# Start-up ordering on the Pool engine around the fill of the ones rows in the stacked K operand, in a raw-semaphore pipelined transformer layer

A Trainium2 kernel in raw Bass, reviewed for correctness before it was run.

## The reference

~~~python
import numpy as np
import jax
import jax.numpy as jnp
def _softmax(x, axis=-1):
    return jax.nn.softmax(x, axis=axis)
def _gelu(x):
    return jax.nn.gelu(x, approximate=True)
def _silu(x):
    return jax.nn.silu(x)
def _sigmoid(x):
    return jax.nn.sigmoid(x)
def _layernorm(x, axis=-1, eps=1e-5):
    m = jnp.mean(x, axis=axis, keepdims=True)
    v = jnp.var(x, axis=axis, keepdims=True)
    return (x - m) / jnp.sqrt(v + eps)
def _scatter_add(tgt, idx, src, axis=0):
    return tgt.at[idx].add(src)
def _segment_sum(src, seg, n):
    return jax.ops.segment_sum(src, seg, n)
kernel_name = 'mk_conv_seq_d1_conv_nhwc128_465bcd'
def setup_inputs(seed: int = 0):
    np.random.seed(seed)
    _w = jnp.asarray
    def _rec_inputs():
        import jax
        import jax.numpy as jnp
        _gk = jax.random.key(seed)
        x = -0.0003929 + 0.9999 * jax.random.normal(jax.random.fold_in(_gk, 1), (16, 64, 128, 128), jnp.float32)
        return x
    x = _rec_inputs()
    def _L0_conv_setup():
        import jax, jax.numpy as jnp
        import numpy as np
        B, R, K, M = (16, 64, 128, 128)
        H, D = (8, 16)
        FF = 512
        EPS = 1e-05
        def _layernorm(x, g, b):
            mu = jnp.mean(x, axis=-1, keepdims=True)
            var = jnp.mean(jnp.square(x - mu), axis=-1, keepdims=True)
            return (x - mu) * jax.lax.rsqrt(var + EPS) * g + b
        key = jax.random.key(seed)
        ks = jax.random.split(key, 16)
        s = 1.0 / np.sqrt(M)
        sf = 1.0 / np.sqrt(FF)
        return {'route': jax.random.normal(ks[0], (B, R, K, M), dtype=jnp.float32), 'wq': jax.random.uniform(ks[1], (M, M), jnp.float32, -s, s), 'bq': jax.random.uniform(ks[2], (M,), jnp.float32, -s, s), 'wk': jax.random.uniform(ks[3], (M, M), jnp.float32, -s, s), 'bk': jax.random.uniform(ks[4], (M,), jnp.float32, -s, s), 'wv': jax.random.uniform(ks[5], (M, M), jnp.float32, -s, s), 'bv': jax.random.uniform(ks[6], (M,), jnp.float32, -s, s), 'wo': jax.random.uniform(ks[7], (M, M), jnp.float32, -s, s), 'bo': jax.random.uniform(ks[8], (M,), jnp.float32, -s, s), 'w1': jax.random.uniform(ks[9], (M, FF), jnp.float32, -s, s), 'b1': jax.random.uniform(ks[10], (FF,), jnp.float32, -s, s), 'w2': jax.random.uniform(ks[11], (FF, M), jnp.float32, -sf, sf), 'b2': jax.random.uniform(ks[12], (M,), jnp.float32, -sf, sf), 'ln1_g': jnp.ones((M,), jnp.float32), 'ln1_b': jnp.zeros((M,), jnp.float32), 'ln2_g': jnp.ones((M,), jnp.float32), 'ln2_b': jnp.zeros((M,), jnp.float32)}
    _L0_conv_all = _L0_conv_setup()
    _L0_conv_in = {k: v for k, v in _L0_conv_all.items() if k in ('wq', 'bq', 'wk', 'bk', 'wv', 'bv', 'wo', 'bo', 'w1', 'b1', 'w2', 'b2', 'ln1_g', 'ln1_b', 'ln2_g', 'ln2_b', )}
    del _L0_conv_all
    return {
        "x": x,
        "L0_conv_wq": _L0_conv_in["wq"],
        "L0_conv_bq": _L0_conv_in["bq"],
        "L0_conv_wk": _L0_conv_in["wk"],
        "L0_conv_bk": _L0_conv_in["bk"],
        "L0_conv_wv": _L0_conv_in["wv"],
        "L0_conv_bv": _L0_conv_in["bv"],
        "L0_conv_wo": _L0_conv_in["wo"],
        "L0_conv_bo": _L0_conv_in["bo"],
        "L0_conv_w1": _L0_conv_in["w1"],
        "L0_conv_b1": _L0_conv_in["b1"],
        "L0_conv_w2": _L0_conv_in["w2"],
        "L0_conv_b2": _L0_conv_in["b2"],
        "L0_conv_ln1_g": _L0_conv_in["ln1_g"],
        "L0_conv_ln1_b": _L0_conv_in["ln1_b"],
        "L0_conv_ln2_g": _L0_conv_in["ln2_g"],
        "L0_conv_ln2_b": _L0_conv_in["ln2_b"],
    }
def reference(x, L0_conv_wq, L0_conv_bq, L0_conv_wk, L0_conv_bk, L0_conv_wv, L0_conv_bv, L0_conv_wo, L0_conv_bo, L0_conv_w1, L0_conv_b1, L0_conv_w2, L0_conv_b2, L0_conv_ln1_g, L0_conv_ln1_b, L0_conv_ln2_g, L0_conv_ln2_b):
    import jax
    import jax.numpy as jnp
    def _L0_conv_ref(route, wq, bq, wk, bk, wv, bv, wo, bo, w1, b1, w2, b2, ln1_g, ln1_b, ln2_g, ln2_b):
        import jax, jax.numpy as jnp
        import numpy as np
        B, R, K, M = (16, 64, 128, 128)
        H, D = (8, 16)
        FF = 512
        EPS = 1e-05
        def _layernorm(x, g, b):
            mu = jnp.mean(x, axis=-1, keepdims=True)
            var = jnp.mean(jnp.square(x - mu), axis=-1, keepdims=True)
            return (x - mu) * jax.lax.rsqrt(var + EPS) * g + b
        b_, r_, k_, m_ = route.shape
        q = (route @ wq + bq).reshape(b_, r_, k_, H, D)
        k = (route @ wk + bk).reshape(b_, r_, k_, H, D)
        v = (route @ wv + bv).reshape(b_, r_, k_, H, D)
        scores = jnp.einsum('brkhd,brnhd->brknh', q, k) / D ** 0.5
        attn = jax.nn.softmax(scores, axis=3)
        out = jnp.einsum('brknh,brnhd->brkhd', attn, v).reshape(b_, r_, k_, m_)
        out = out @ wo + bo
        x = _layernorm(route + out, ln1_g, ln1_b)
        ff = jax.nn.relu(x @ w1 + b1) @ w2 + b2
        return _layernorm(x + ff, ln2_g, ln2_b)
    def _gn(v, G=32, eps=1e-5):
        B_, H_, W_, C_ = v.shape
        g = v.reshape(B_, H_, W_, G, C_ // G)
        m = jnp.mean(g, axis=(1, 2, 4), keepdims=True)
        s = jnp.var(g, axis=(1, 2, 4), keepdims=True)
        return ((g - m) / jnp.sqrt(s + eps)).reshape(v.shape)
    def _ln_c(v, eps=1e-6):
        m = jnp.mean(v, axis=-1, keepdims=True)
        s = jnp.var(v, axis=-1, keepdims=True)
        return (v - m) / jnp.sqrt(s + eps)
    def _ln_t(v, eps=1e-5):
        m = jnp.mean(v, axis=-1, keepdims=True)
        s = jnp.var(v, axis=-1, keepdims=True)
        return (v - m) / jnp.sqrt(s + eps)
    def _to_tokens(v):
        B_, H_, W_, C_ = v.shape
        return v.reshape(B_, H_ * W_, C_)
    def _from_tokens(t, like):
        return t.reshape(like.shape)
    x = _L0_conv_ref(x, L0_conv_wq, L0_conv_bq, L0_conv_wk, L0_conv_bk, L0_conv_wv, L0_conv_bv, L0_conv_wo, L0_conv_bo, L0_conv_w1, L0_conv_b1, L0_conv_w2, L0_conv_b2, L0_conv_ln1_g, L0_conv_ln1_b, L0_conv_ln2_g, L0_conv_ln2_b)
    return x
_drawn_inputs = setup_inputs
def setup_inputs(seed=0):
    import zlib
    import numpy as np
    out = dict(_drawn_inputs(seed))
    spreads = {'L0_conv_ln1_g': (1.0, 0.2),
     'L0_conv_ln1_b': (0.0, 0.1),
     'L0_conv_ln2_g': (1.0, 0.2),
     'L0_conv_ln2_b': (0.0, 0.1)}
    factors = {'L0_conv_wq': 3.992,
     'L0_conv_bq': 8.0,
     'L0_conv_wk': 3.997,
     'L0_conv_bk': 8.0,
     'L0_conv_b1': 2.85}
    for name, (base, spread) in spreads.items():
        noise = np.random.default_rng([zlib.crc32(name.encode()), seed]).standard_normal(out[name].shape)
        drawn = base * np.exp(spread * noise) if base else spread * noise
        out[name] = jnp.asarray(drawn.astype(out[name].dtype))
    for name, factor in factors.items():
        out[name] = (out[name] * factor).astype(out[name].dtype)
    return out
~~~

## The kernel before

This version failed with a data race:

~~~text
RaceCondition: Serialization hazard (Pool instruction with Q7 core 6 writing SBUF partitions 96-111 then Pool instruction with Q7 core 0 writing SBUF partitions 96-111): the earlier instruction is Pool instruction #15 and engine Pool is only synchronized with Pool instructions through #13 when the current instruction issues; two Q7 cores both reading, or both writing, the same 16 SBUF partitions at the same time can corrupt data and hang the Pool engine (seen on trn2 hardware). Make the Pool engine wait for the earlier instruction's completion before it issues the current one.
Earlier instruction:
I-2108 :  PL TensorTensor wait:S[mid_split]>=2 out=[dt.bfloat16@parts_set+2560:[[6144, 128], [1, 512]]] in=[dt.float32@rest_sb_set+512:[[1024, 128], [1, 512]], dt.bfloat16@parts_set+2048:[[6144, 128], [1, 512]]] op=AluOpType.subtract  update:S[lo_split]++1
Current instruction:
I-2110 :  PL Memset wait:S[xT_joined]>=1 out=[dt.bfloat16@stack_set+3166208:[[32768, 3], [8192, 2], [1, 4096]]] mode=Const constant=16256  update:S[stack_ones_set]++1
~~~

~~~python
import concourse.bass as bass
from concourse import mybir
from contextlib import ExitStack
F32 = mybir.dt.float32
BF16 = mybir.dt.bfloat16
F32R = mybir.dt.float32r
ALU = mybir.AluOpType
ACT = mybir.ActivationFunctionType
AX = mybir.AxisListType
P = 128
H, D = 8, 16
SEQS = 4
T = SEQS * P
FF = 512
FC = FF // P
HU = 4
VW = 32
EPS = 1e-5
HI, MID, LO = range(3)
REST = 1
Q_PARTS = (HI, HI, HI, MID, MID, LO)
K_PARTS = (HI, MID, LO, HI, MID, HI)
PROD = len(Q_PARTS) * D
STACK_DMAS = 2 * len(Q_PARTS)
MAXROWS = 3
UNROLL = 48
LEAD = 8
DMA = 16
def build(nc, x, wq, bq, wk, bk, wv, bv, wo, bo, w1, b1, w2, b2, g1, be1, g2, be2, out):
    n_seq = x.shape[0] * x.shape[1]
    G = n_seq // SEQS
    LAST = LEAD + (G - LEAD) // UNROLL * UNROLL
    assert UNROLL % 4 == 0 and LEAD < LAST < G
    x_g = x.rearrange("b r k m -> (b r) k m").rearrange("(g s) k m -> g k s m", s=SEQS)
    out_g = out.rearrange("b r k m -> (b r) k m").rearrange("(g s) k m -> g k s m", s=SEQS)
    with ExitStack() as ctx:
        def sb(name, shape, dt=F32):
            return ctx.enter_context(nc.sbuf_tensor(name, shape, dt))
        def sem(name):
            return ctx.enter_context(nc.semaphore(name))
        wq_in, wk_in = sb("wq_in", [P, H, D]), sb("wk_in", [P, H, D])
        wq_parts, wk_parts = sb("wq_parts", [P, 2, P], F32R), sb("wk_parts", [P, 2, P], F32R)
        wv_sb, wo_sb = sb("wv_sb", [P, P]), sb("wo_sb", [P, P])
        w1_sb, w2_sb = sb("w1_sb", [P, FF]), sb("w2_sb", [P, FC, P])
        w1g_sb, w1_parts = sb("w1g_sb", [P, FF]), sb("w1_parts", [P, 2, FF], F32R)
        bq_col, bk_col, bv_col, g1_col, be1_col = (sb(n, [P, 1]) for n in ("bq_col", "bk_col", "bv_col", "g1_col", "be1_col"))
        b1_col = sb("b1_col", [P, FC])
        bo_row, b2_row = sb("bo_row", [P, SEQS, P]), sb("b2_row", [P, SEQS, P])
        be1_row, g1_row = sb("be1_row", [P, SEQS, P]), sb("g1_row", [P, SEQS, P])
        g2_row, be2_row = sb("g2_row", [P, SEQS, P]), sb("be2_row", [P, SEQS, P])
        bv_wide, ident = sb("bv_wide", [P, P]), sb("ident", [P, P])
        minus_half, minus_one, eps_sb = (sb(n, [P, SEQS]) for n in ("minus_half", "minus_one", "eps_sb"))
        pause = sb("pause", [P, 1])
        x_sb = sb("x_sb", [P, 2, SEQS, P])
        xb_sb = sb("xb_sb", [P, 4, SEQS, P])
        xT_sb, xT_parts = sb("xT_sb", [P, T]), sb("xT_parts", [P, 2, T], F32R)
        parts = sb("parts", [P, 2, 6, T], BF16)
        rest_sb = sb("rest_sb", [P, 2, T])
        stack = sb("stack", [PROD + MAXROWS, 4, 2, H, T], BF16)
        v_ones = sb("v_ones", [P, 4, SEQS, H, VW])
        max_sb = sb("max_sb", [P, 2, H, SEQS])
        max_parts = sb("max_parts", [H * SEQS, MAXROWS, P], BF16)
        prob_sb = sb("prob_sb", [P, 2, H * P])
        ob_sb = sb("ob_sb", [P, 2, HU * P])
        recip = sb("recip", [P, 2, 4 * HU])
        o_sb = sb("o_sb", [P, T])
        onT_sb = sb("onT_sb", [P, T])
        z_sb, n_sb, x1_sb = sb("z_sb", [P, SEQS, P]), sb("n_sb", [P, SEQS, P]), sb("x1_sb", [P, SEQS, P])
        x1g_sb = sb("x1g_sb", [P, SEQS, P])
        nT_parts = sb("nT_parts", [P, 2, T], F32R)
        h_sb = sb("h_sb", [P, FC, T])
        y_sb, m_sb, mg_sb = sb("y_sb", [P, SEQS, P]), sb("m_sb", [P, SEQS, P]), sb("mg_sb", [P, SEQS, P])
        out_sb = sb("out_sb", [P, 2, SEQS, P])
        st1, mv1, ve1, rs1, minus_m1, shift1 = sb("st1", [P, SEQS, 6]), sb("mv1", [P, SEQS, 2]), sb("ve1", [P, SEQS]), *(sb(n, [P, SEQS]) for n in ("rs1", "minus_m1", "shift1"))
        st2, mv2, ve2, rs2, minus_m2, shift2 = sb("st2", [P, SEQS, 6]), sb("mv2", [P, SEQS, 2]), sb("ve2", [P, SEQS]), *(sb(n, [P, SEQS]) for n in ("rs2", "minus_m2", "shift2"))
        s_ps, sT_ps = (ctx.enter_context(nc.psum_tensor(n, [P, H * P], F32)) for n in ("s_ps", "sT_ps"))
        oT_ps, A, B, C = (ctx.enter_context(nc.psum_tensor(n, [P, T], F32)) for n in ("oT_ps", "bankA", "bankB", "bankC"))
        qk_loaded, qk_made, consts_loaded = sem("qk_loaded"), sem("qk_made"), sem("consts_loaded")
        ident_zero, ident_set, consts_set = sem("ident_zero"), sem("ident_set"), sem("consts_set")
        stack_ones_set = sem("stack_ones_set")
        bv_wide_set, w_products_done, consts_made = sem("bv_wide_set"), sem("w_products_done"), sem("consts_made")
        w1g_set, w_hi_set = sem("w1g_set"), sem("w_hi_set")
        x_loaded = [sem("x_loaded0"), sem("x_loaded1")]
        stack_loaded = [sem("stack_loaded0"), sem("stack_loaded1")]
        max_rows_loaded = sem("max_rows_loaded")
        out_stored = [sem("out_stored0"), sem("out_stored1")]
        xT_done, q_done, k_done, v_done = sem("xT_done"), sem("q_done"), sem("k_done"), sem("v_done")
        s_done, maxT_done, sT_done, pv_done = sem("s_done"), sem("maxT_done"), sem("sT_done"), sem("pv_done")
        wo_done = sem("wo_done")
        nT_done, f1_done, f2_done = sem("nT_done"), sem("f1_done"), sem("f2_done")
        xT_hi, hi_split, v_copied, exp_done = sem("xT_hi"), sem("hi_split"), sem("v_copied"), sem("exp_done")
        nT_hi, h_ready = sem("nT_hi"), sem("h_ready")
        oT_turned, onT_made = sem("oT_turned"), sem("onT_made")
        n_done, m_done = sem("n_done"), sem("m_done")
        rest_made, mid_split, max_done, nT_lo, xT_lo = sem("rest_made"), sem("mid_split"), sem("max_done"), sem("nT_lo"), sem("xT_lo")
        max_hi, max_rest_made, max_mid, max_parts_made = sem("max_hi"), sem("max_rest_made"), sem("max_mid"), sem("max_parts_made")
        recip_made, o_normed = sem("recip_made"), sem("o_normed")
        z_done, st1_done, mv1_done = sem("z_done"), sem("st1_done"), sem("mv1_done")
        y_done, st2_done, mv2_done = sem("y_done"), sem("st2_done"), sem("mv2_done")
        xb_done, lo_split, ve1_done, rs1_done = sem("xb_done"), sem("lo_split"), sem("ve1_done"), sem("rs1_done")
        x1g_done, x1_done, ve2_done, rs2_done = sem("x1g_done"), sem("x1_done"), sem("ve2_done"), sem("rs2_done")
        shift1_done, shift2_done = sem("shift1_done"), sem("shift2_done")
        xT_joined, mg_done, out_ready = sem("xT_joined"), sem("mg_done"), sem("out_ready")
        def live(t, r, lag):
            return not isinstance(t, int) or 0 <= r - lag < G
        def upto(t, r, lag, per=1, plus=0):
            plus += per * (r - lag)
            if isinstance(t, int):
                return min(plus, per * G) if plus > 0 else None
            return t * per + plus if plus else t * per
        def upto_dma(t, r, lag, before=0, per=DMA):
            plus = per * ((r - lag) // 2 + 1 - before)
            if isinstance(t, int):
                return plus if plus > 0 else None
            return t * (per // 2) + plus if plus else t * (per // 2)
        def scored(w):
            return (1, 0) if w == 3 else (2, w + 1)
        def attended(w):
            return (4, w + 2) if w < 2 else (3, w - 2)
        def iterate(eng, step, begin, first, last, lags):
            for r in range(begin, first):
                step(0, r)
            with eng.Fori(first, last - UNROLL + 1, UNROLL) as t:
                for r in range(UNROLL):
                    step(t, r)
            for r in range(last, G + lags):
                step(0, r)
        N_QK, N_CONST, N_SET, N_MADE = 5, 11 + 2 * H, 4, 4
        block = ctx.enter_context(nc.Block())
        @block.sync
        def _(sp):
            def row(v):
                return v.rearrange("(a b m) -> a b m", a=1, b=1).broadcast_to([P, SEQS, P])
            def col(v):
                return v.rearrange("(p a) -> p a", a=1)
            def by_feature(v):
                return v.rearrange("(h d a) -> d h a", h=H, a=1)
            sp.dma_start(x_sb[:, 0], x_g[0]).then_inc(x_loaded[0], DMA)
            for dst, src in ((wq_in[:].rearrange("p h d -> p (h d)"), wq), (wk_in[:].rearrange("p h d -> p (h d)"), wk), (wv_sb[:], wv),
                             (bq_col[:], by_feature(bq)), (bk_col[:], by_feature(bk))):
                sp.dma_start(dst, src, allow_slow_non_contiguous=True).then_inc(qk_loaded, DMA)
            for dst, src in ((w1_sb[:], w1),
                             (w2_sb[:], w2.rearrange("(c p) m -> p c m", p=P)),
                             (g1_col[:], col(g1)), (be1_col[:], col(be1)),
                             (b1_col[:], b1.rearrange("(c p) -> p c", p=P)),
                             (bo_row[:], row(bo)), (b2_row[:], row(b2)), (be1_row[:], row(be1)),
                             (g1_row[:], row(g1)), (g2_row[:], row(g2)), (be2_row[:], row(be2))):
                sp.dma_start(dst, src, allow_slow_non_contiguous=True).then_inc(consts_loaded, DMA)
            for h in range(H):
                at = (h % HU) * VW + (h // HU) * D
                sp.dma_start(wo_sb[at:at + D], wo[h * D:(h + 1) * D]).then_inc(consts_loaded, DMA)
                sp.dma_start(bv_col[at:at + D], col(bv[h * D:(h + 1) * D]),
                             allow_slow_non_contiguous=True).then_inc(consts_loaded, DMA)
            def step(t, r):
                if live(t, r, 7):
                    sp.wait_ge(out_ready, upto(t, r, 7, plus=1))
                    sp.dma_start(out_g[t + (r - 7)], out_sb[:, (r - 7) % 2]).then_inc(out_stored[(r - 7) % 2], DMA)
                if live(t, r, -1):
                    if (v := upto(t, r, 0)) is not None:
                        sp.wait_ge(xT_done, v)
                    if (v := upto(t, r, 0)) is not None:
                        sp.wait_ge(xb_done, v)
                    sp.dma_start(x_sb[:, (r + 1) % 2], x_g[t + (r + 1)]).then_inc(x_loaded[(r + 1) % 2], DMA)
                if live(t, r, 2):
                    sp.wait_ge(max_parts_made, upto(t, r, 2, plus=1))
                    for part in range(MAXROWS):
                        sp.dma_start(stack[PROD + part:PROD + part + 1, (r - 2) % 4, 0],
                                     max_parts[:, part]).then_inc(max_rows_loaded, DMA)
                if live(t, r, 0):
                    for c, order in enumerate((Q_PARTS, K_PARTS)):
                        sp.wait_ge(lo_split, upto(t, r, 0, per=2, plus=c + 1))
                        for j, part in enumerate(order):
                            sp.dma_start(stack[j:PROD:len(Q_PARTS), r % 4, c].rearrange("d h x -> d (h x)"),
                                         parts[:, r % 2, 3 * c + part]).then_inc(stack_loaded[r % 2], DMA)
            iterate(sp, step, 0, LEAD, LAST, 7)
            sp.wait_ge(out_stored[(G - 2) % 2], upto_dma(0, G - 2, 0))
            sp.wait_ge(out_stored[(G - 1) % 2], upto_dma(0, G - 1, 0))
        @block.gpsimd
        def _(pool):
            pool.memset(ident[:], 0.0).then_inc(ident_zero, 1)
            pool.wait_ge(ident_zero, 1)
            pool.affine_select(out=ident[:], in_=ident[:], compare_op=ALU.not_equal, fill=1.0, base=0,
                               pattern=[[-1, P]], channel_multiplier=1).then_inc(ident_set, 1)
            pool.memset(v_ones[:], 1.0).then_inc(consts_set, 1)
            pool.memset(minus_half[:], -0.5).then_inc(consts_set, 1)
            pool.memset(minus_one[:], -1.0).then_inc(consts_set, 1)
            pool.memset(eps_sb[:], EPS).then_inc(consts_set, 1)
            pool.wait_ge(consts_set, N_SET)
            pool.memset(stack[PROD:PROD + MAXROWS, 0:2, 1], 1.0).then_inc(stack_ones_set, 1)
            def lo_part(t, r, c):
                pool.wait_ge(mid_split, upto(t, r, 0, per=2, plus=c + 1))
                if (v := upto_dma(t, r, 0, before=1, per=STACK_DMAS * DMA)) is not None:
                    pool.wait_ge(stack_loaded[r % 2], v)
                pool.tensor_tensor(parts[:, r % 2, 3 * c + LO], rest_sb[:, c], parts[:, r % 2, 3 * c + MID],
                                   ALU.subtract).then_inc(lo_split, 1)
            def normalise(t, r, half):
                pool.wait_ge(recip_made, upto(t, r, 4, per=2, plus=half + 1))
                if (v := upto(t, r, 4)) is not None:
                    pool.wait_ge(onT_made, v)
                pool.tensor_tensor(o_sb[:, 2 * half * P:2 * (half + 1) * P].rearrange("p (c d) -> p c d", d=D),
                                   ob_sb[:, half].rearrange("p (c w) -> p c w", w=VW)[:, :, 0:D],
                                   recip[:, half].unsqueeze(2).broadcast_to([P, 4 * HU, D]), ALU.mult).then_inc(o_normed, 1)
            def step(t, r):
                if live(t, r, 6):
                    pool.wait_ge(n_done, upto(t, r, 6, plus=1))
                    if (v := upto(t, r, 6)) is not None:
                        pool.wait_ge(x1_done, v)
                    pool.tensor_tensor(x1g_sb[:], n_sb[:], g1_row[:], ALU.mult).then_inc(x1g_done, 1)
                    pool.wait_ge(x1g_done, upto(t, r, 6, plus=1))
                    if (v := upto(t, r, 6, per=2)) is not None:
                        pool.wait_ge(y_done, v)
                    pool.tensor_tensor(x1_sb[:], x1g_sb[:], be1_row[:], ALU.add).then_inc(x1_done, 1)
                if live(t, r, 5):
                    pool.wait_ge(mv1_done, upto(t, r, 5, plus=1))
                    if (v := upto(t, r, 5)) is not None:
                        pool.wait_ge(n_done, v)
                    pool.tensor_tensor(minus_m1[:], mv1[:, :, 0], minus_one[:], ALU.mult)
                    pool.tensor_tensor(ve1[:], mv1[:, :, 1], eps_sb[:], ALU.add).then_inc(ve1_done, 1)
                    pool.wait_ge(ve1_done, upto(t, r, 5, plus=1))
                    pool.tensor_tensor(rs1[:], ve1[:], minus_half[:], ALU.pow).then_inc(rs1_done, 1)
                    pool.wait_ge(rs1_done, upto(t, r, 5, plus=1))
                    pool.tensor_tensor(shift1[:], minus_m1[:], rs1[:], ALU.mult).then_inc(shift1_done, 1)
                if live(t, r, 4):
                    normalise(t, r, 0)
                if live(t, r, 1):
                    pool.wait_ge(x_loaded[(r - 1) % 2], upto_dma(t, r, 1))
                    if (v := upto(t, r, 5, plus=1)) is not None:
                        pool.wait_ge(z_done, v)
                    pool.tensor_tensor(xb_sb[:, (r - 1) % 4], x_sb[:, (r - 1) % 2], bo_row[:],
                                       ALU.add).then_inc(xb_done, 1)
                if live(t, r, 0):
                    pool.wait_ge(xT_lo, upto(t, r, 0, plus=1))
                    if (v := upto(t, r, 0)) is not None:
                        pool.wait_ge(v_done, v)
                    pool.tensor_tensor(xT_sb[:], xT_parts[:, HI].bitcast(F32), xT_parts[:, REST].bitcast(F32),
                                       ALU.add).then_inc(xT_joined, 1)
                if live(t, r, 7):
                    pool.wait_ge(m_done, upto(t, r, 7, per=2, plus=2))
                    if (v := upto(t, r, 7)) is not None:
                        pool.wait_ge(out_ready, v)
                    pool.tensor_tensor(mg_sb[:], m_sb[:], g2_row[:], ALU.mult).then_inc(mg_done, 1)
                    pool.wait_ge(mg_done, upto(t, r, 7, plus=1))
                    if (v := upto_dma(t, r, 7, before=1)) is not None:
                        pool.wait_ge(out_stored[(r - 7) % 2], v)
                    pool.tensor_tensor(out_sb[:, (r - 7) % 2], mg_sb[:], be2_row[:], ALU.add).then_inc(out_ready, 1)
                if live(t, r, 6):
                    pool.wait_ge(mv2_done, upto(t, r, 6, plus=1))
                    if (v := upto(t, r, 6, per=2)) is not None:
                        pool.wait_ge(m_done, v)
                    pool.tensor_tensor(minus_m2[:], mv2[:, :, 0], minus_one[:], ALU.mult)
                    pool.tensor_tensor(ve2[:], mv2[:, :, 1], eps_sb[:], ALU.add).then_inc(ve2_done, 1)
                    pool.wait_ge(ve2_done, upto(t, r, 6, plus=1))
                    pool.tensor_tensor(rs2[:], ve2[:], minus_half[:], ALU.pow).then_inc(rs2_done, 1)
                    pool.wait_ge(rs2_done, upto(t, r, 6, plus=1))
                    pool.tensor_tensor(shift2[:], minus_m2[:], rs2[:], ALU.mult).then_inc(shift2_done, 1)
                if live(t, r, 4):
                    normalise(t, r, 1)
                if live(t, r, 0):
                    lo_part(t, r, 0)
                    lo_part(t, r, 1)
            pool.wait_ge(stack_ones_set, 1)
            step(0, 0)
            pool.wait_ge(xT_joined, 1)
            pool.memset(stack[PROD:PROD + MAXROWS, 2:4, 1], 1.0).then_inc(stack_ones_set, 1)
            pool.wait_ge(stack_ones_set, 2)
            pool.wait_ge(consts_loaded, N_CONST * DMA)
            pool.wait_ge(consts_made, N_MADE)
            iterate(pool, step, 1, LEAD, LAST, 7)
        @block.scalar
        def _(act):
            act.wait_ge(qk_loaded, N_QK * DMA)
            def hi_part(t, r, c):
                act.wait_ge((q_done, k_done)[c], upto(t, r, 0, plus=1))
                if (v := upto_dma(t, r, 0, before=1, per=STACK_DMAS * DMA)) is not None:
                    act.wait_ge(stack_loaded[r % 2], v)
                act.activation(parts[:, r % 2, 3 * c + HI], (A, C)[c][:], ACT.Identity,
                               bias=(bq_col, bk_col)[c][:]).then_inc(hi_split, 1)
            def mid_part(t, r, c):
                act.wait_ge(rest_made, upto(t, r, 0, per=2, plus=c + 1))
                act.activation(parts[:, r % 2, 3 * c + MID], rest_sb[:, c], ACT.Copy).then_inc(mid_split, 1)
            def relu(t, r, lag, c):
                act.wait_ge(f1_done, upto(t, r, lag, per=FC, plus=c + 1))
                if (v := upto(t, r, lag, per=2)) is not None:
                    act.wait_ge(f2_done, v)
                act.activation(h_sb[:, c], (B, C)[c % 2][:], ACT.Relu, bias=b1_col[:, c:c + 1]).then_inc(h_ready, 1)
            def apply2(t, r, lag, half):
                act.wait_ge(shift2_done, upto(t, r, lag, plus=1))
                if (v := upto(t, r, lag)) is not None:
                    act.wait_ge(mg_done, v)
                for s in (2 * half, 2 * half + 1):
                    ins = act.activation(m_sb[:, s], y_sb[:, s], ACT.Identity, bias=shift2[:, s:s + 1],
                                         scale=rs2[:, s:s + 1])
                ins.then_inc(m_done, 1)
            def exponentials(t, r, w):
                lag, s = attended(w)
                if live(t, r, lag):
                    act.wait_ge(sT_done, upto(t, r, lag, per=SEQS, plus=s + 1))
                    if (v := upto(t, r, lag, per=2, plus=s // 2)) is not None:
                        act.wait_ge(pv_done, v)
                    act.activation(prob_sb[:, s % 2], sT_ps[:], ACT.Exp, scale=float(D) ** -0.5).then_inc(exp_done, 1)
            def step(t, r):
                exponentials(t, r, 0)
                if live(t, r, 6):
                    relu(t, r, 6, 2)
                    relu(t, r, 6, 3)
                exponentials(t, r, 1)
                if live(t, r, 0):
                    act.wait_ge(xT_done, upto(t, r, 0, plus=1))
                    if (v := upto(t, r, 0)) is not None:
                        act.wait_ge(k_done, v)
                    if (v := upto(t, r, 0)) is not None:
                        act.wait_ge(xT_joined, v)
                    act.activation(xT_parts[:, HI], A[:], ACT.Copy).then_inc(xT_hi, 1)
                if live(t, r, 7):
                    apply2(t, r, 7, 1)
                if live(t, r, 5):
                    act.wait_ge(shift1_done, upto(t, r, 5, plus=1))
                    if (v := upto(t, r, 5)) is not None:
                        act.wait_ge(nT_done, v)
                    if (v := upto(t, r, 5)) is not None:
                        act.wait_ge(x1g_done, v)
                    for s in range(SEQS):
                        ins = act.activation(n_sb[:, s], z_sb[:, s], ACT.Identity, bias=shift1[:, s:s + 1],
                                             scale=rs1[:, s:s + 1])
                    ins.then_inc(n_done, 1)
                exponentials(t, r, 2)
                if live(t, r, 5):
                    act.wait_ge(nT_done, upto(t, r, 5, plus=1))
                    if (v := upto(t, r, 5, per=FC)) is not None:
                        act.wait_ge(f1_done, v)
                    act.activation(nT_parts[:, HI], B[:], ACT.Copy).then_inc(nT_hi, 1)
                if live(t, r, 0):
                    hi_part(t, r, 0)
                    hi_part(t, r, 1)
                exponentials(t, r, 3)
                if live(t, r, 0):
                    mid_part(t, r, 0)
                    mid_part(t, r, 1)
                if live(t, r, 5):
                    relu(t, r, 5, 0)
                    relu(t, r, 5, 1)
                if live(t, r, 0):
                    act.wait_ge(v_done, upto(t, r, 0, plus=1))
                    if (v := upto(t, r, 3, per=2)) is not None:
                        act.wait_ge(pv_done, v)
                    act.activation(v_ones[:, r % 4, :, :, 0:D], A[:].rearrange("p (s h d) -> p s h d", s=SEQS, h=H),
                                   ACT.Copy).then_inc(v_copied, 1)
                if live(t, r, 6):
                    apply2(t, r, 6, 0)
            act.wait_ge(consts_set, N_SET)
            step(0, 0)
            act.wait_ge(consts_loaded, N_CONST * DMA)
            act.wait_ge(consts_made, N_MADE)
            iterate(act, step, 1, LEAD, LAST, 7)
        @block.vector
        def _(dve):
            dve.wait_ge(qk_loaded, N_QK * DMA)
            for k, (w_parts, w_in) in enumerate(((wq_parts, wq_in), (wk_parts, wk_in))):
                w_hi, w_rest = (w_parts[:, part].rearrange("p (d h) -> p h d", h=H) for part in (HI, REST))
                dve.tensor_copy(w_hi, w_in[:]).then_inc(w_hi_set, 1)
                dve.wait_ge(w_hi_set, k + 1)
                dve.tensor_tensor(w_rest, w_in[:], w_hi.bitcast(F32), ALU.subtract).then_inc(qk_made, 1)
            def rest(t, r, c):
                dve.wait_ge(hi_split, upto(t, r, 0, per=2, plus=c + 1))
                if (v := upto(t, r, 0, per=2, plus=c - 1)) is not None:
                    dve.wait_ge(lo_split, v)
                dve.scalar_tensor_tensor(rest_sb[:, c], (A, C)[c][:], (bq_col, bk_col)[c][:],
                                         parts[:, r % 2, 3 * c + HI], ALU.add, ALU.subtract).then_inc(rest_made, 1)
            def turn_out(t, r, half):
                dve.wait_ge(pv_done, upto(t, r, 4, per=2, plus=half + 1))
                if (v := upto(t, r, 4, per=2, plus=half)) is not None:
                    dve.wait_ge(o_normed, v)
                dve.transpose(ob_sb[:, half].rearrange("p (s b f d) -> p s f b d", s=2, b=4, f=2),
                              oT_ps[:].rearrange("p (s f b q) -> p s f b q", s=2, f=2, b=4)).then_inc(oT_turned, 1)
            def invert(t, r, half):
                dve.wait_ge(oT_turned, upto(t, r, 4, per=2, plus=half + 1))
                dve.reciprocal(recip[:, half], ob_sb[:, half].rearrange("p (c w) -> p c w", w=VW)[:, :, D]).then_inc(recip_made, 1)
            def turn_back(t, r):
                dve.wait_ge(o_normed, upto(t, r, 4, per=2, plus=2))
                if (v := upto(t, r, 4)) is not None:
                    dve.wait_ge(wo_done, v)
                dve.transpose(onT_sb[:], o_sb[:]).then_inc(onT_made, 1)
            def row_max(t, r, w):
                lag, s = scored(w)
                if live(t, r, lag):
                    dve.wait_ge(s_done, upto(t, r, lag, per=SEQS, plus=s + 1))
                    if (v := upto(t, r, lag, plus=-1)) is not None:
                        dve.wait_ge(maxT_done, v)
                    dve.reduce_max(max_sb[:, (r - lag) % 2, :, s], s_ps[:].rearrange("p (h k) -> p h k", h=H),
                                   AX.X).then_inc(max_done, 1)
            def add_y(t, r, half):
                k = 2 * half
                dve.wait_ge(f2_done, upto(t, r, 6, per=2, plus=half + 1))
                dve.wait_ge(x1_done, upto(t, r, 6, plus=1))
                if (v := upto(t, r, 6, per=2, plus=half - 1)) is not None:
                    dve.wait_ge(m_done, v)
                if (v := upto(t, r, 6)) is not None:
                    dve.wait_ge(mv2_done, v)
                dve.tensor_tensor(y_sb[:, k:k + 2], (B, C)[half][:, 0:2 * P].rearrange("p (s m) -> p s m", s=2),
                                  x1_sb[:, k:k + 2], ALU.add).then_inc(y_done, 1)
            def statistics(t, r, lag, src, st, seqs, st_done):
                for s in seqs:
                    ins = dve.bn_stats(st[:, s], src[:, s])
                if seqs[-1] == SEQS - 1:
                    ins.then_inc(st_done, 1)
            def aggregate(t, r, lag, st, mv, st_done, mv_done):
                dve.wait_ge(st_done, upto(t, r, lag, plus=1))
                dve.memset(pause[:], 0.0)
                for s in range(SEQS):
                    ins = dve.bn_aggr(mv[:, s], st[:, s])
                ins.then_inc(mv_done, 1)
            def step(t, r):
                if live(t, r, 4):
                    turn_out(t, r, 0)
                row_max(t, r, 0)
                if live(t, r, 5):
                    dve.wait_ge(wo_done, upto(t, r, 5, plus=1))
                    dve.wait_ge(xb_done, upto(t, r, 5, plus=1))
                    if (v := upto(t, r, 5)) is not None:
                        dve.wait_ge(n_done, v)
                    if (v := upto(t, r, 5)) is not None:
                        dve.wait_ge(mv1_done, v)
                    dve.tensor_tensor(z_sb[:], A[:].rearrange("p (s m) -> p s m", s=SEQS), xb_sb[:, (r - 5) % 4],
                                      ALU.add).then_inc(z_done, 1)
                    dve.wait_ge(z_done, upto(t, r, 5, plus=1))
                    statistics(t, r, 5, z_sb, st1, range(SEQS), st1_done)
                    if (v := upto(t, r, 5)) is not None:
                        dve.wait_ge(n_done, v)
                    aggregate(t, r, 5, st1, mv1, st1_done, mv1_done)
                if live(t, r, 4):
                    invert(t, r, 0)
                row_max(t, r, 1)
                if live(t, r, 0):
                    dve.wait_ge(xT_hi, upto(t, r, 0, plus=1))
                    if (v := upto(t, r, 0)) is not None:
                        dve.wait_ge(k_done, v)
                    if (v := upto(t, r, 0)) is not None:
                        dve.wait_ge(xT_joined, v)
                    dve.tensor_tensor(xT_parts[:, REST], A[:], xT_parts[:, HI].bitcast(F32),
                                      ALU.subtract).then_inc(xT_lo, 1)
                if live(t, r, 6):
                    add_y(t, r, 0)
                    dve.wait_ge(y_done, upto(t, r, 6, per=2, plus=1))
                    statistics(t, r, 6, y_sb, st2, (0, 1), st2_done)
                    add_y(t, r, 1)
                    dve.wait_ge(y_done, upto(t, r, 6, per=2, plus=2))
                    statistics(t, r, 6, y_sb, st2, (2, 3), st2_done)
                    if (v := upto(t, r, 6, per=2)) is not None:
                        dve.wait_ge(m_done, v)
                    aggregate(t, r, 6, st2, mv2, st2_done, mv2_done)
                if live(t, r, 4):
                    turn_out(t, r, 1)
                row_max(t, r, 2)
                if live(t, r, 4):
                    invert(t, r, 1)
                if live(t, r, 5):
                    dve.wait_ge(nT_hi, upto(t, r, 5, plus=1))
                    if (v := upto(t, r, 5, per=FC)) is not None:
                        dve.wait_ge(f1_done, v)
                    dve.tensor_tensor(nT_parts[:, REST], B[:], nT_parts[:, HI].bitcast(F32),
                                      ALU.subtract).then_inc(nT_lo, 1)
                if live(t, r, 0):
                    rest(t, r, 0)
                    rest(t, r, 1)
                if live(t, r, 2):
                    mT, max_rest = oT_ps[0:H * SEQS, 0:P], oT_ps[0:H * SEQS, P:2 * P]
                    dve.wait_ge(maxT_done, upto(t, r, 2, plus=1))
                    if (v := upto(t, r, 2, per=MAXROWS * DMA)) is not None:
                        dve.wait_ge(max_rows_loaded, v)
                    dve.tensor_scalar(max_parts[:, HI], mT, -1.0, None, ALU.mult).then_inc(max_hi, 1)
                    dve.wait_ge(max_hi, upto(t, r, 2, plus=1))
                    dve.scalar_tensor_tensor(max_rest, mT, -1.0, max_parts[:, HI],
                                             ALU.mult, ALU.subtract).then_inc(max_rest_made, 1)
                    dve.wait_ge(max_rest_made, upto(t, r, 2, plus=1))
                    dve.tensor_copy(max_parts[:, MID], max_rest).then_inc(max_mid, 1)
                    dve.wait_ge(max_mid, upto(t, r, 2, plus=1))
                    dve.tensor_tensor(max_parts[:, LO], max_rest, max_parts[:, MID],
                                      ALU.subtract).then_inc(max_parts_made, 1)
                row_max(t, r, 3)
                if live(t, r, 4):
                    turn_back(t, r)
            step(0, 0)
            dve.wait_ge(consts_loaded, N_CONST * DMA)
            dve.wait_ge(consts_set, N_SET)
            dve.wait_ge(ident_set, 1)
            dve.tensor_scalar(w1g_sb[:], w1_sb[:], g1_col[:], None, ALU.mult).then_inc(w1g_set, 1)
            dve.wait_ge(w1g_set, 1)
            dve.tensor_copy(w1_parts[:, HI], w1g_sb[:]).then_inc(w_hi_set, 1)
            dve.wait_ge(w_hi_set, 3)
            dve.tensor_tensor(w1_parts[:, REST], w1g_sb[:], w1_parts[:, HI].bitcast(F32), ALU.subtract).then_inc(consts_made, 1)
            dve.tensor_scalar(bv_wide[:], ident[:], 0.0, bv_col[:], ALU.mult, ALU.add).then_inc(bv_wide_set, 1)
            dve.tensor_tensor(be1_row[:], be1_row[:], b2_row[:], ALU.add).then_inc(consts_made, 1)
            dve.wait_ge(w_products_done, 2)
            dve.tensor_tensor(bo_row[:], s_ps[:, 0:T].rearrange("p (s m) -> p s m", s=SEQS), bo_row[:],
                              ALU.add).then_inc(consts_made, 1)
            dve.tensor_tensor(b1_col[:], s_ps[:, T:T + FC], b1_col[:], ALU.add).then_inc(consts_made, 1)
            iterate(dve, step, 1, LEAD, LAST, 6)
        @block.tensor
        def _(pe):
            pe.wait_ge(ident_set, 1)
            pe.wait_ge(qk_made, 2)
            def transposes(bank, srcs):
                for k, src in enumerate(srcs):
                    ins = pe.transpose(bank[:, k * P:(k + 1) * P], src, ident[:])
                return ins
            def three_products(bank, w, xs):
                for k, (a, b) in enumerate(((HI, HI), (HI, REST), (REST, HI))):
                    ins = pe.matmul(bank, w[:, a], xs[:, b], start=k == 0, stop=k == 2)
                return ins
            def hidden(t, r, lag, c):
                if c == 0:
                    pe.wait_ge(nT_lo, upto(t, r, lag, plus=1))
                elif c == 1:
                    pe.wait_ge(rest_made, upto(t, r, 0, per=2, plus=2))
                    if not live(t, r, 0) and (v := upto(t, r, 6, per=2, plus=2)) is not None:
                        pe.wait_ge(y_done, v)
                else:
                    pe.wait_ge(h_ready, upto(t, r, lag, per=FC, plus=c - 1))
                three_products((B, C)[c % 2][:], w1_parts[:, :, c * P:(c + 1) * P], nT_parts).then_inc(f1_done, 1)
            def down(t, r, half):
                pe.wait_ge(h_ready, upto(t, r, 6, per=FC, plus=FC))
                for s in range(2):
                    tok = slice((2 * half + s) * P, (2 * half + s + 1) * P)
                    for c in range(FC):
                        ins = pe.matmul((B, C)[half][:, s * P:(s + 1) * P], h_sb[:, c, tok], w2_sb[:, c],
                                        start=c == 0, stop=c == FC - 1)
                ins.then_inc(f2_done, 1)
            def scores(t, r, w):
                lag, s = scored(w)
                if live(t, r, lag):
                    tok = slice(s * P, (s + 1) * P)
                    if s == 0:
                        pe.wait_ge(stack_loaded[(r - lag) % 2], upto_dma(t, r, lag, per=STACK_DMAS * DMA))
                    if (v := upto(t, r, lag, per=SEQS, plus=s)) is not None:
                        pe.wait_ge(max_done, v)
                    for h in range(H):
                        ins = pe.matmul(s_ps[:, h * P:(h + 1) * P], stack[0:PROD, (r - lag) % 4, 0, h, tok],
                                        stack[0:PROD, (r - lag) % 4, 1, h, tok], start=True, stop=True)
                    ins.then_inc(s_done, 1)
            def scores_turned(t, r, w):
                lag, s = attended(w)
                if live(t, r, lag):
                    tok = slice(s * P, (s + 1) * P)
                    if s == 0:
                        pe.wait_ge(max_rows_loaded, upto(t, r, lag, per=MAXROWS * DMA, plus=MAXROWS * DMA))
                    if (v := upto(t, r, lag, per=SEQS, plus=s)) is not None:
                        pe.wait_ge(exp_done, v)
                    for h in range(H):
                        ins = pe.matmul(sT_ps[:, h * P:(h + 1) * P], stack[:, (r - lag) % 4, 1, h, tok],
                                        stack[:, (r - lag) % 4, 0, h, tok], start=True, stop=True)
                    ins.then_inc(sT_done, 1)
            def attend(t, r, lag, half):
                pe.wait_ge(exp_done, upto(t, r, lag, per=SEQS, plus=2 * half + 2))
                pe.wait_ge(v_copied, upto(t, r, lag, plus=1))
                if (v := upto(t, r, lag, per=2, plus=half)) is not None:
                    pe.wait_ge(oT_turned, v)
                for k in range(2):
                    for h in range(H):
                        j, f = h % HU, h // HU
                        ins = pe.matmul(oT_ps[j * VW:(j + 1) * VW, (2 * k + f) * P:(2 * k + f + 1) * P],
                                        v_ones[:, (r - lag) % 4, 2 * half + k, h], prob_sb[:, k, h * P:(h + 1) * P],
                                        start=True, stop=True)
                ins.then_inc(pv_done, 1)
            def step(t, r):
                scores(t, r, 0)
                scores_turned(t, r, 0)
                if live(t, r, 5):
                    pe.wait_ge(onT_made, upto(t, r, 5, plus=1))
                    pe.wait_ge(v_copied, upto(t, r, 0))
                    for s in range(SEQS):
                        ins = pe.matmul(A[:, s * P:(s + 1) * P], onT_sb[:, s * P:(s + 1) * P], wo_sb[:],
                                        start=True, stop=True)
                    ins.then_inc(wo_done, 1)
                if live(t, r, 6):
                    hidden(t, r, 6, 2)
                    hidden(t, r, 6, 3)
                if live(t, r, 0):
                    pe.wait_ge(x_loaded[r % 2], upto_dma(t, r, 0))
                    if (v := upto(t, r, 5, plus=1)) is not None:
                        pe.wait_ge(z_done, v)
                    elif (v := upto(t, r, 0)) is not None:
                        pe.wait_ge(v_copied, v)
                    transposes(A, [x_sb[:, r % 2, s] for s in range(SEQS)]).then_inc(xT_done, 1)
                scores(t, r, 1)
                scores_turned(t, r, 1)
                if live(t, r, 6):
                    down(t, r, 0)
                    down(t, r, 1)
                if live(t, r, 4):
                    attend(t, r, 4, 1)
                scores(t, r, 2)
                scores_turned(t, r, 2)
                if live(t, r, 5):
                    pe.wait_ge(n_done, upto(t, r, 5, plus=1))
                    if (v := upto(t, r, 6, per=2, plus=1)) is not None:
                        pe.wait_ge(y_done, v)
                    transposes(B, [n_sb[:, s] for s in range(SEQS)]).then_inc(nT_done, 1)
                if live(t, r, 0):
                    pe.wait_ge(xT_lo, upto(t, r, 0, plus=1))
                    three_products(A[:], wq_parts[:], xT_parts).then_inc(q_done, 1)
                    if (v := upto(t, r, 6, per=2, plus=2)) is not None:
                        pe.wait_ge(y_done, v)
                    elif (v := upto(t, r, 0, per=2)) is not None:
                        pe.wait_ge(rest_made, v)
                    three_products(C[:], wk_parts[:], xT_parts).then_inc(k_done, 1)
                scores(t, r, 3)
                scores_turned(t, r, 3)
                if live(t, r, 2):
                    pe.wait_ge(max_done, upto(t, r, 2, per=SEQS, plus=SEQS))
                    if (v := upto(t, r, 4, per=2, plus=2)) is not None:
                        pe.wait_ge(oT_turned, v)
                    elif (v := upto(t, r, 2)) is not None:
                        pe.wait_ge(max_parts_made, v)
                    pe.transpose(oT_ps[0:H * SEQS, 0:P], max_sb[:, (r - 2) % 2].rearrange("p h s -> p (h s)"),
                                 ident[:]).then_inc(maxT_done, 1)
                if live(t, r, 5):
                    hidden(t, r, 5, 0)
                    hidden(t, r, 5, 1)
                if live(t, r, 0):
                    pe.wait_ge(xT_joined, upto(t, r, 0, plus=1))
                    pe.wait_ge(rest_made, upto(t, r, 0, per=2, plus=1))
                    for s in range(SEQS):
                        ins = pe.matmul(A[:, s * P:(s + 1) * P], xT_sb[:, s * P:(s + 1) * P],
                                        wv_sb[:], start=True, stop=True)
                    ins.then_inc(v_done, 1)
                if live(t, r, 3):
                    if live(t, r, 2):
                        pe.wait_ge(max_parts_made, upto(t, r, 2, plus=1))
                    attend(t, r, 3, 0)
            pe.wait_ge(qk_loaded, N_QK * DMA)
            step(0, 0)
            pe.wait_ge(consts_loaded, N_CONST * DMA)
            pe.wait_ge(consts_set, N_SET)
            pe.wait_ge(bv_wide_set, 1)
            for s in range(SEQS):
                ins = pe.matmul(s_ps[:, s * P:(s + 1) * P], bv_wide[:], wo_sb[:], start=True, stop=True)
            ins.then_inc(w_products_done, 1)
            for c in range(FC):
                ins = pe.matmul(s_ps[:, T + c:T + c + 1], w1_sb[:, c * P:(c + 1) * P], be1_col[:], start=True, stop=True)
            ins.then_inc(w_products_done, 1)
            pe.wait_ge(consts_made, N_MADE)
            pe.wait_ge(stack_ones_set, 2)
            iterate(pe, step, 1, LEAD, LAST, 6)
NAMES = ["wq", "bq", "wk", "bk", "wv", "bv", "wo", "bo", "w1", "b1", "w2", "b2", "ln1_g", "ln1_b", "ln2_g", "ln2_b"]
def kernel(**inputs):
    import numpy as _np
    import concourse.bacc as _bacc
    from concourse import mybir as _mybir
    from concourse.bass_utils import run_bass_kernel_spmd as _run
    nc = _bacc.Bacc("TRN2", target_bir_lowering=False, num_devices=1)
    arrays, args = {}, []
    for name in ["x"] + ["L0_conv_" + n for n in NAMES]:
        a = _np.ascontiguousarray(inputs[name])
        arrays[f"in_{name}"] = a
        args.append(nc.dram_tensor(f"in_{name}", a.shape, _mybir.dt.from_np(a.dtype), kind="ExternalInput").ap())
    out = nc.dram_tensor("out", arrays["in_x"].shape, F32, kind="ExternalOutput").ap()
    build(nc, *args, out)
    return _run(nc, [arrays], core_ids=[0]).results[0]["out"]
~~~

## The change

The kernel runs an attention plus feed-forward layer over 256 groups of four sequences, as a software pipeline with hand-placed semaphores on all engines. Group 0's first stage runs before the large constants arrive. The ones rows of the stacked K operand are filled in two parts, two slots before that first stage and two after it. The change makes Pool wait for both of its own `lo_split` increments before the second fill, so the short instruction at partition 96 starts only when the full-height subtractions have finished.

~~~diff
--- before.py
+++ after.py
@@ -259,9 +259,9 @@
                     lo_part(t, r, 0)
                     lo_part(t, r, 1)
             pool.wait_ge(stack_ones_set, 1)
             step(0, 0)
-            pool.wait_ge(xT_joined, 1)
+            pool.wait_ge(lo_split, 2)
             pool.memset(stack[PROD:PROD + MAXROWS, 2:4, 1], 1.0).then_inc(stack_ones_set, 1)
             pool.wait_ge(stack_ones_set, 2)
             pool.wait_ge(consts_loaded, N_CONST * DMA)
             pool.wait_ge(consts_made, N_MADE)
~~~

## The check

The check is the build for the chip, then a run in the instruction-level simulator with its race detector on. The run must end, and the outputs must be finite and agree with the reference within bounds. The ways it can end:

A. it passes
B. a data race: two accesses to the same memory (SBUF, PSUM or DRAM) that nothing orders, a PSUM bank conflict among them
C. a semaphore race: a wait that different increments can meet, or an increment or clear that is not ordered with a wait and can change what the wait sees
D. deadlock or hang: instructions wait on each other for ever, whether the build finds the cycle, the simulator stops, or the run times out
E. NaN or inf turns up in an output or on the way
F. wrong values: finite, but they differ from the reference by more than the check allows
G. a read of memory that was never written or still holds another tile's data, or an access out of bounds
H. the build refuses the kernel: no space, an operand or instruction that the hardware rules do not allow, or a check of the builder such as low-precision accumulation
I. the chip stops the program with an error

## The review, before the run

**The reported hazard.** A Pool instruction starting at partition 0 has Q7 core 6 on partitions 96-111. The memset of `stack[PROD:PROD + MAXROWS, 2:4, 1]` starts at partition 96, so core 0 serves them. The Trainium skill's GPSIMD page says consecutive Pool instructions are no barrier between cores. The old wait on `xT_joined` left the two `lo_part` subtractions after it uncovered.

In `step(0, 0)` only the lag-0 parts are live: `xT_joined`, `lo_part(…,0)`, `lo_part(…,1)`. The last one raises `lo_split` to exactly 2, so `pool.wait_ge(lo_split, 2)` covers the very instruction named in the report. Only Pool increments `lo_split`.

On the far side, `pool.wait_ge(stack_ones_set, 2)` precedes `iterate`. The first fill is fenced by `consts_set, N_SET` before and `stack_ones_set, 1` after. Every other Pool instruction starts at partition 0.

**Could the new wait hang?** The subtractions need `mid_split` 1 and 2, hence ACT and DVE in their own `step(0, 0)`, hence PE's q and k. None of these needs `stack_ones_set`, `consts_made` or a later Pool instruction. PE waits `stack_ones_set, 2` only after its `step(0, 0)`. No cycle.

**Ones rows.** The memset touches rows 96-98 of operand 1. The stack DMAs write rows 0-95, and the max rows go to operand 0, so no bytes overlap. `scores_turned` reads them only after PE's wait for 2.

**Start-up constants.** `N_CONST` is 11+16=27, matching the issued DMAs. `wv`, `bq_col` and `bk_col` are in the five `qk_loaded` DMAs. `consts_made` gets four DVE increments. `s_ps` is reused for scores only after them.

**Loop arithmetic.** G=256, LAST=248, and Fori runs t=8,56,…,200, five trips. UNROLL and LEAD are multiples of 4, so slot indices agree. The tails reach lag 7 on SP, ACT and Pool and lag 6 on PE and DVE.

**PSUM.** The tensors take 2+2+4=8 banks.
- A: wo waits `v_copied`, transposes wait `z_done`, q waits `xT_lo`, v waits `rest_made`.
- B: hidden 0 waits `nT_lo`, hidden 2 waits `h_ready`, the next transposes wait `y_done`.
- C: k waits `y_done` or `rest_made`, hidden 1 waits `rest_made` 2r+2, with `y_done` added in the tail.
- `oT_ps`: attend waits `max_parts_made` and `oT_turned`; maxT waits `oT_turned` 2(r-4)+2.
- ACT and DVE reads of one bank are chained by `xT_hi`, `hi_split` and `nT_hi`.

**Stack slots.** Group r overwrites group r-4's slot. PE's last read of r-4 is w=1 in step r, before q(r). The DMA follows q(r) through `q_done`, `hi_split`, `rest_made`, `mid_split` and `lo_split`.

**DMA semaphores.** `stack_loaded` has one semaphore per parity. `lo_part` waits for group r-2's full 192 before group r's DMAs can start, so increments do not mix. The `x_loaded`, `max_rows_loaded` and `out_stored` chains close likewise.

**Other reuse.** `rest_sb` waits `lo_split` 2r-1 and 2r. `prob_sb` waits `pv_done` 2g+s//2. `v_ones` waits `pv_done` 2(r-3). `max_sb` waits `maxT_done` g-1. `xb_sb` waits `z_done` r-4. `mv1`, `mv2`, `rs` and `shift` wait `n_done` or `m_done`. All hold.

**Deadlock over a full step.** The closest chain is z, transposes, `xT_hi`, `xT_lo`, `add_y`, nT, q, `hi_split`, rest, maxT, `max_parts`, attend. Each wait points to an earlier place in this step or to an earlier step.

**Values.** Part order (d h) agrees between weights, biases and stack rows. The head placement of `wo_sb` and `bv_col` matches the 32×32 turns. `b2` is folded into `be1_row`, while `b1_col` uses the unmodified `be1_col`. Subtracting the row maximum keeps exp bounded.

**Least trusted place.** The steady state and the tail deserve least trust. The previous run stopped in start-up, so its report says nothing about them, and split-product accuracy is judged only by reading.

A 91%, B 3%, C 1%, D 1%, E 0.5%, F 2%, G 0.5%, H 0.5%, I 0.5%.

Forecast: A

## The result

The version passed the check. It also gave the right result on a Trainium2 chip.

## Why

**The hazard that was there.** The version before stopped on Pool instruction #15, followed by the memset at `stack[PROD:PROD + MAXROWS, 2:4, 1]`. PROD is 6·16 = 96, so core 0 serves partitions 96-98 in that memset. Core 6 serves them in any full-height instruction. The printed earlier instruction waits for `S[mid_split]>=2` and updates `lo_split`. In `lo_part` that is c = 1, because the wait is `plus=c + 1`. Its output offset of 2560 is 5·512, the `3 * c + LO` slice, which agrees.

Counting backwards in Pool order, `lo_part(…, 0)` is #14 and the addition that raises `xT_joined` is #13. The old wait on `xT_joined` therefore covered exactly through #13, as the report says.

**Why the new wait closes it.** Only lag-0 work is live in `step(0, 0)`, so `lo_split` is raised there once by #14 and once by #15. `pool.wait_ge(lo_split, 2)` is met only after #15 completes. No other engine raises that semaphore. The two versions differ in this one line: one was stopped by the race detector, the other passed.

Slips, not run: a wait for 1 would have covered #14 and left #15 open. A wait for 3 would never be met, because Pool's third increment comes in `iterate`, which stands after the wait.

**The other side of the memset.** `pool.wait_ge(stack_ones_set, 2)` stands between the memset and `iterate`. Without it the next full-height Pool instruction could put core 6 on partitions 96-111 while core 0 is still writing three of them (not run). The first fill is held the same way by `pool.wait_ge(consts_set, N_SET)` and `pool.wait_ge(stack_ones_set, 1)`.

**Why the later wait does not hang.** Pool now waits for work that depends on `mid_split` 1 and 2. ACT gives these inside its own `step(0, 0)`, after `rest_made` from DVE, which needs `hi_split`, which needs `q_done` and `k_done` from PE. All of these stand before those engines' waits on `consts_loaded` and `consts_made`. PE's `pe.wait_ge(stack_ones_set, 2)` stands after PE's `step(0, 0)`, so nothing Pool needs is held behind the memset it has yet to issue. Moving that wait ahead of PE's `step(0, 0)` would close a cycle (not run).

**What the fills share with other accesses.** The stack DMAs write rows 0 to PROD - 1, and the max rows go to operand 0. The ones are in rows 96-98 of operand 1 and are written once per slot. Only `scores_turned` reads those rows, and PE has waited for 2 before any trip in which it is live.

**Slot and buffer reuse.** The stack has four slots. PE's last read of group r-4, in `scores_turned(t, r, 1)`, stands before the q product of group r. The DMA that overwrites the slot follows that product through `hi_split`, `rest_made`, `mid_split` and `lo_split`. The check found no race in this chain or any other.

**Not settled.** The runs do not show which other waits are necessary or how large the accuracy margin is.

## On a chip

The GPSIMD page of the Trainium skill says that consecutive Pool instructions are no barrier between Q7 cores, and the tool message says the overlap was seen to corrupt data and hang on trn2. A simulator pass alone leaves open how the engines interleave on silicon. Here the chip also gave the right result, which shows nothing about interleavings that did not occur in that run.

## The review in hindsight

The forecast of a pass was right. The deciding step was: "The last one raises `lo_split` to exactly 2, so `pool.wait_ge(lo_split, 2)` covers the very instruction named in the report." It rested on counting which parts of `step(0, 0)` are live, and the printed wait and update of the earlier instruction confirm it.

The review also checked two further things. It traced `mid_split` back through ACT, DVE and PE to show that none of them needs the pending memset. It also found the fence after the memset, which protects the next full-height instruction from the same overlap in reverse.

It named the steady state and tail as least trusted because the earlier run had stopped in start-up. That was a sound limit on the evidence, and the passing run has since covered those trips. The DMA semaphore lines are terse: `x_loaded`, `max_rows_loaded` and `out_stored` are said to "close likewise" without numbers. The outcome does not contradict them.

## What to carry to other kernels

When a short Pool instruction starts at a partition other than 0, check whether a different Q7 core serves its partitions than in the neighbouring Pool instructions that touch them, both reading or both writing, as here; if so, it needs a completion wait or an explicit drain between it and each of them. Choose the semaphore of the last Pool compute instruction issued before it and count that semaphore's increments up to that point, checking that no other instruction or engine can raise it to that count earlier. Then check that what the new wait depends on stands, in every engine's code, before any wait for the instruction it delays or for a later Pool instruction.
